# A change to a kernel

A Trainium2 kernel in raw Bass. Each change is traced through the code before it is run; then its result is given, and at the end why.

## The inputs

From the reference program:

~~~python
kernel_name = 'mk_conv_preact_d2_conv_nhwc768_r2_d5494c'
~~~

The reference program's inputs, by name, type and shape:

~~~text
x: float32 [32, 14, 14, 384]
L0_conv_Wx: float32 [1152, 384]
L0_conv_bx: float32 [1152]
L0_conv_Wh: float32 [1152, 384]
L0_conv_bh: float32 [1152]
L0_conv_Wp: float32 [384, 384]
L1_conv_in_proj_w: float32 [384, 384]
L1_conv_conv_w: float32 [192, 1, 3, 3]
L1_conv_conv_b: float32 [192]
L1_conv_x_proj_w: float32 [4, 56, 192]
L1_conv_dt_projs_w: float32 [4, 192, 24]
L1_conv_dt_projs_b: float32 [4, 192]
L1_conv_A_logs: float32 [768, 16]
L1_conv_Ds: float32 [768]
L1_conv_out_norm_g: float32 [192]
L1_conv_out_norm_b: float32 [192]
L1_conv_out_proj_w: float32 [384, 192]
~~~

## The kernel

This version passes the check below. Parts that the changes do not touch are left out, as marked.

~~~python
from contextlib import ExitStack
import concourse.bass as bass
from concourse import mybir
F32 = mybir.dt.float32
BF16 = mybir.dt.bfloat16
ALU = mybir.AluOpType
ACT = mybir.ActivationFunctionType
B, H, W, C = 32, 14, 14, 384
T = H * W
KC = C // 128
R_BANK, Z_BANK, N_BANK = 0, 2, 4
NJ = 4
CJ = C // NJ
SEQ = KC * B
G3 = 3 * CJ
GN = 12
GT = GN // KC
PAIRS = B // 2
DI = C // 2
N = 16
R = 24
K4 = 4
T2 = 2 * T
TC = 3 * T
GRP = 12
GC = 4 * T
RING = 6
HALF_C = GC // 2
DEC = 3
KS = (0, 2, 1, 3)
CHUNK = 16 * T
EPS = 1e-5
UNROLL = 32
A_LOG_MAX = 88.72
P_CW, P_CB, P_DTB, P_AL, P_DS, P_G, P_B = 0, 9, 10, 14, 78, 82, 83
NP = 84
def build(nc, x_seq, x_pair, wx, wh, bx, bh, wp, win, par, xproj, dtproj, wout, out):
    x1_dram = nc.dram_tensor("x1_dram", [PAIRS, 128, KC * T2], F32)
    z_dram = nc.dram_tensor("z_dram", [PAIRS, 128, TC], F32)
    xc_dram = nc.dram_tensor("xc_dram", [PAIRS, 128, TC], F32)
    b_by_state = nc.dram_tensor("b_by_state", [K4, N, 2, T], F32)
    b_by_image = nc.dram_tensor("b_by_image", [K4, 2, N, T], F32)
    with ExitStack() as ctx:
        def sb(name, shape, dt=F32):
            return ctx.enter_context(nc.sbuf_tensor(name, shape, dt))
        def sem(name):
            return ctx.enter_context(nc.semaphore(name))
        arena = sb("arena", [128, T * SEQ])
# ... lines 49 to 52 left out
        par01 = sb("par01", [128, NP])
        par2 = sb("par2", [128, NP])
# ... lines 55 to 58 left out
        ident = sb("ident", [128, 128])
# ... lines 60 to 62 left out
        wout01 = sb("wout01", [128, C])
        wout2 = sb("wout2", [128, 2, C])
        avg = sb("avg", [128, 6, 128])
        centring = sb("centring", [128, 6, 128])
# ... lines 67 to 96 left out
        x1 = sb("x1", [128, KC, T2])
# ... lines 98 to 104 left out
        ps = ctx.enter_context(nc.psum_tensor("ps", [128, 8, 512], F32))
        seq = arena[:, :].rearrange("p (c t) -> p c t", t=T)
        used = [0]
        def carve(cols):
            a = arena[:, used[0]:used[0] + cols]
            used[0] += cols
            return a
# ... lines 112 to 127 left out
        z_fin = carve(TC)
        y_hw = carve(TC)
        y_wh = carve(TC)
        yc = carve(TC)
        ysq = carve(TC)
        rs = carve(TC)
        o_sb = xhat[:, :, :]
# ... lines 135 to 152 left out
        def conv_taps(eng, i, taps):
            for tap in taps:
                for pad, conv, rows, table, step in convs:
                    win_ = pad[:, tap // 3:tap // 3 + rows, tap % 3:tap % 3 + W]
                    dst = conv[:, 0:rows, :]
                    wv = table[:, P_CW + tap:P_CW + tap + 1]
                    if tap == 0:
                        ins = eng.tensor_scalar(dst, win_, wv, table[:, P_CB:P_CB + 1], ALU.mult, ALU.add)
                    else:
                        eng.wait_ge(step, i * 9 + tap)
                        ins = eng.scalar_tensor_tensor(dst, win_, wv, dst, ALU.mult, ALU.add)
                    ins.then_inc(step, 1)
        def two_images(rows):
            return rows.rearrange("p (b r) w -> p b r w", b=2)[:, :, 0:H, :]
        def group_aps(g):
            if g < 8:
                return (lambda a: a[:, 0:T2].unsqueeze(1).broadcast_to([128, 2, T2]),
                        lambda bank: ps[:, bank:bank + 2, 0:T2],
                        lambda a: a.rearrange("p (m c) -> p m c", m=2))
            return (lambda a: a[:, T2:TC].unsqueeze(1).unsqueeze(1).broadcast_to([128, 2, 2, T]),
                    lambda bank: ps[:, bank:bank + 2, 0:T2].rearrange("p m (q t) -> p m q t", q=2),
                    lambda a: a.rearrange("p (m q t) -> p m q t", m=2, q=2))
        def half_cols(hf):
            return slice(hf * HALF_C, (hf + 1) * HALF_C)
        block = ctx.enter_context(nc.Block())
        PARAM_LOADS, LATE_LOADS = 6 + 2 * NJ, 8
        NQ = 4
        QUARTER = SEQ // NQ
        @block.sync
        def _(sp):
# ... lines 183 to 207 left out
            def load_x(i):
                sp.wait_ge(s["xin_ready"], i * 16)
                sp.dma_start(flat(x_in), dram(x_pair, i)).then_inc(s["xin_ready"], 16)
            def spill_z(i):
                sp.wait_ge(s["z_ready"], i * 2 + 2)
                sp.dma_start(dram(z_dram, i), z_out[:, :]).then_inc(s["z_spilled"], 16)
            def spill_xc(i):
                sp.wait_ge(s["xc_ready"], i * 2 + 2)
                sp.dma_start(dram(xc_dram, i), xc_out[:, :]).then_inc(s["xc_spilled"], 16)
            def spill_a(i):
                sp.wait_ge(s["x1_ready"], i + 1)
                sp.wait_ge(s["x1_spilled"], i * 16)
                sp.dma_start(dram(x1_dram, i), flat(x1)).then_inc(s["x1_spilled"], 16)
# ... lines 221 to 239 left out
            def spill_b(P, k):
                sp.wait_ge(s["xdbl_ready"], P * 2 + 2)
                for img in range(2):
                    sp.dma_start(b_by_state[k][:, img, :], xdbl[N * img:N * img + N, 0:T]).then_inc(s["b_spilled"], 16)
                sp.dma_start(b_by_image[k].rearrange("i n t -> (i n) t"), xdbl[0:2 * N, 0:T]).then_inc(s["b_spilled"], 16)
# ... lines 245 to 264 left out
            def fin_loads(i):
                sp.dma_start(z_fin, dram(z_dram, i)).then_inc(s["fin_z"], 16)
                sp.dma_start(flat(x1), dram(x1_dram, i)).then_inc(s["fin_x1"], 16)
            def next_x(i):
                sp.wait_ge(s["skipped"], i + 1)
                sp.dma_start(xc, dram(xc_dram, i + 1)).then_inc(s["xc_loaded"], 16)
            def store(i):
                sp.wait_ge(s["o_ready"], i * 3 + 3)
                sp.dma_start(dram(out, i), o_sb.rearrange("p a b -> p (a b)")).then_inc(s["out_stored"], 16)
            def pair(i, head, last):
                for st in range(K4):
                    ahead = not (last and st == K4 - 1)
                    P1, k1 = i * 4 + (st + 1), KS[(st + 1) % K4]
                    if ahead:
                        spill_b(P1, k1)
                        spread_b(P1, k1, 0)
                    if st == 1 and not last:
                        next_x(i)
                    if ahead:
                        spread_b(P1, k1, 1)
                    if st == 3 and not head:
                        store(i - 1)
                    if ahead:
                        spread_b(P1, k1, 2)
                    if st == 3:
                        if not head:
                            sp.wait_ge(s["out_stored"], i * 16)
                        fin_loads(i)
            pair(0, True, False)
            with nc.Fori(1, PAIRS - 1, engines=[sp.engine], hint_back_edge=True) as i:
                pair(i, False, False)
            pair(PAIRS - 1, False, True)
            store(PAIRS - 1)
            sp.wait_ge(s["out_stored"], 16 * PAIRS)
        @block.gpsimd
        def _(pool):
            pool.memset(dt_w[:, :, :, :], 0.0).then_inc(s["dt_w_clear"], 1)
            pool.memset(ident[:, :], 0.0).then_inc(s["ident0"], 1)
            pool.wait_ge(s["ident0"], 1)
            pool.affine_select(out=ident[:, :], in_=ident[:, :], compare_op=ALU.not_equal, fill=1.0, base=0,
                               pattern=[[-1, 128]], channel_multiplier=1).then_inc(s["ident_ready"], 1)
            g = gavg[:, :].rearrange("p (g i) -> p g i", i=GT)
            pool.memset(gavg[:, :], 1.0 / GN).then_inc(s["gavg_step"], 1)
# ... lines 308 to 329 left out
            def norm(t, p, first=False):
                if not first:
                    pool.wait_ge(s["x_ready"], t)
                pool.tensor_tensor(x_tmp[:, :], tok(t), gmean[:, :], ALU.subtract).then_inc(s["xs_tmp"], 1)
                pool.wait_ge(s["xs_tmp"], t + 1)
                if not first:
                    pool.wait_ge(s["xpart_done"], t - 1)
                pool.tensor_tensor(x_cur[:, p, :], x_tmp[:, :], grstd[:, :], ALU.mult).then_inc(s["x_ready"], 1)
            def tok(t):
                return seq[:, :, bass.ds(t, 1)].rearrange("p c o -> p (c o)") if not isinstance(t, int) else seq[:, :, t]
            def keep(t, p):
                pool.wait_ge(s["h_ready"], t + 2)
                pool.tensor_copy(tok(t), h_t[:, p, :]).then_inc(s["hist_done"], 1)
# ... lines 343 to 352 left out
            def rstd_c(i):
                pool.wait_ge(s["gn_step"], i * 8 + 7)
                pool.tensor_tensor(grstd[:, 0:2], gsum[:, 0:2], neg_half[:, 0:2], ALU.pow
                    ).then_inc(s["rstd_ready"], 1)
# ... lines 357 to 360 left out
            def resid_of(P, st):
                pool.wait_ge(s["xdbl_ready"], P * 2 + 2)
                pool.tensor_tensor(resid[0:96, :], xdbl[0:96, T:T2], bcs[st][0:96, :], ALU.subtract
                    ).then_inc(s["resid_ready"], 1)
            def low_parts(P, st):
                pool.wait_ge(s["mid_ready"], P * 2 + 2)
                pool.tensor_tensor(bcs[st][64:96, :], resid[64:96, :], midt[64:96, :], ALU.subtract
                    ).then_inc(s["parts_ready"], 1)
                pool.wait_ge(s["parts_ready"], P + 1)
# ... lines 370 to 387 left out
            def drive(P, st, g, G, early):
                dux, _, view = group_aps(g)
                b = st % 2
                if g == 0:
                    pool.wait_ge(s["du_ready"], P + 1)
                if g % 4 == 0:
                    pool.wait_ge(s[f"b_chunk{g // 4}"], P * 16 + 16 if g < 8 else P * 32 + 32)
                if not early:
                    pool.wait_ge(s["reduced"], G - (RING - 1))
                src = b_chunk[g // 4][:, g % 4 * GC:(g % 4 + 1) * GC]
                pool.tensor_tensor(view(hb[(st * GRP + g) % RING]), dux(du[b]), view(src), ALU.mult
                    ).then_inc(s["drive_ready"], 1)
            def normed(i):
                pool.wait_ge(s["rstd2_step"], i * 3 + 3)
                pool.tensor_tensor(ysq, yc, rs, ALU.mult).then_inc(s["norm_step"], 1)
            def gated(i):
                pool.wait_ge(s["affine_done"], i * 2 + 2)
                pool.wait_ge(s["fin_z"], i * 16 + 16)
                pool.tensor_tensor(yc, ysq, z_fin, ALU.mult).then_inc(s["gated"], 1)
            pool.wait_ge(s["xc_loaded"], 16)
            resid_of(0, 0)
# ... lines 409 to 411 left out
            def pair(i, head, last):
                for st in range(K4):
                    P = i * 4 + st
                    P1, n1, k1 = i * 4 + (st + 1), (st + 1) % K4, KS[(st + 1) % K4]
                    ahead = not (last and st == K4 - 1)
                    for g in range(GRP):
                        drive(P, st, g, i * (K4 * GRP) + (st * GRP + g), head and st * GRP + g < RING)
                        if (st, g) == (2, 4) and not head:
                            normed(i - 1)
                        if (st, g) == (2, 7) and not head:
                            gated(i - 1)
                        if not ahead:
                            continue
                        if g == 4:
                            resid_of(P1, n1)
                        if g == 8:
                            pool.wait_ge(s["drive_ready"], i * (K4 * GRP) + (st * GRP + g + 1))
                            low_parts(P1, n1)
                        if g >= 10:
                            for n in (0, 1) if g == 10 else (2, 3):
                                delta_step(n, P1, k1, n1 % 2, head and st == 0)
            pair(0, True, False)
            with nc.Fori(1, PAIRS - 1, engines=[pool.engine], hint_back_edge=True) as i:
                pair(i, False, False)
            pair(PAIRS - 1, False, True)
            normed(PAIRS - 1)
            gated(PAIRS - 1)
        @block.vector
        def _(dve):
            dve.memset(h_nat[:, :], 0.0).then_inc(s["const_ready"], 1)
            dve.memset(h_t[:, 1, :], 0.0).then_inc(s["h_ready"], 1)
            dve.memset(blocks[:, :], 0.0).then_inc(s["blocks_ready"], 1)
            dve.wait_ge(s["blocks_ready"], 1)
            for j in range(NJ):
                dve.memset(blocks[32 * j:32 * j + 32, 32 * j:32 * j + 32], 1.0).then_inc(s["blocks_ready"], 1)
            dve.memset(bc_w[:, :, :, :, :], 0.0).then_inc(s["bcw_step"], 1)
            dve.memset(avg[:, :, :], 0.0).then_inc(s["setup_step"], 1)
            dve.wait_ge(s["setup_step"], 1)
            dve.memset(avg[:, 0, :], 1.0 / DI).then_inc(s["setup_step"], 1)
            dve.memset(avg[0:64, 1, :], 1.0 / DI).then_inc(s["setup_step"], 1)
            dve.memset(avg[64:128, 2, :], 1.0 / DI).then_inc(s["setup_step"], 1)
            dve.memset(avg[0:64, 3, 0:64], 1.0 / DI).then_inc(s["setup_step"], 1)
            dve.memset(avg[64:128, 3, 64:128], 1.0 / DI).then_inc(s["setup_step"], 1)
            dve.memset(wout2[64:128, 0, :], 0.0).then_inc(s["setup_step"], 1)
            dve.memset(wout2[0:64, 1, :], 0.0).then_inc(s["setup_step"], 1)
            dve.memset(avg[:, 4, 0:64], 1.0 / DI).then_inc(s["setup_step"], 1)
            dve.memset(avg[:, 5, 64:128], 1.0 / DI).then_inc(s["setup_step"], 1)
            for q in range(NQ):
                dve.wait_ge(s[f"xload{q}"], 16)
# ... lines 461 to 466 left out
            dve.wait_ge(s["a_gn"], 1)
            dve.tensor_reduce(gsum_b[:, :], by_image, mybir.AxisListType.X, ALU.add).then_inc(s["a_gn"], 1)
            dve.wait_ge(s["params_in"], 16 * PARAM_LOADS)
            for at, from_x, from_h in ((0, CJ, 0), (CJ, 2 * CJ, 2 * CJ), (2 * CJ, 0, None), (G3, None, CJ)):
# ... lines 471 to 571 left out
            def per_image(a):
                return a.rearrange("p (b k) h -> p b (k h)", b=2)
# ... lines 574 to 602 left out
            def variance(i):
                dve.wait_ge(s["g2_ready"], i + 1)
                dve.tensor_scalar(gsum[:, 0:2], ps[:, 7, 0:2], 1.0 / T, EPS, ALU.mult, ALU.add
                    ).then_inc(s["gn_step"], 1)
            def shift(i):
                dve.wait_ge(s["rstd_ready"], i + 1)
                dve.scalar_tensor_tensor(gmean[:, 0:2], gmean[:, 0:2], -1.0, grstd[:, 0:2], ALU.mult, ALU.mult
                                         ).then_inc(s["gn_step"], 1)
            def convolve(i, taps, first=False):
                if taps[0] == 0:
                    dve.wait_ge(s["pad_ready"], i * 2 + 2)
                    if not first:
                        dve.wait_ge(s["xc_ready"], i * 2)
                conv_taps(dve, i, taps)
# ... lines 617 to 621 left out
            def norm_and_convolve(i, first=False):
                add_and_stats(i)
                if not first:
                    convolve(i - 2, range(4, 6))
                deviations(i)
                if not first:
                    convolve(i - 2, range(6, 9))
                variance(i)
                convolve(i - 1, range(0, 2), first)
                shift(i)
                convolve(i - 1, range(2, 4))
# ... lines 633 to 639 left out
            def scan(st, g, hf, G):
# ... lines 641 to 646 left out
                if KS[st] < 2:
                    dve.tensor_tensor_scan(h, ps[:, bank, 0:HALF_C], h, 0.0, ALU.mult, ALU.add
                        ).then_inc(s["scan_done"], 1)
                else:
                    dve.tensor_tensor_scan(h[:, ::-1], ps[:, bank, 1:HALF_C + 1][:, ::-1], h[:, ::-1], 0.0, ALU.mult, ALU.add
                                           ).then_inc(s["scan_done"], 1)
            def read_out(st, g, G):
                _, bank, view = group_aps(g)
                h = view(hb[(st * GRP + g) % RING])
                dve.wait_ge(s["scan_done"], G * 2 + 2)
                dve.wait_ge(s["c_ready"], G + 1)
                dve.tensor_tensor(h, h, bank(3), ALU.mult).then_inc(s["readout_ready"], 1)
            def pair(i, head, last):
                for st in range(K4):
                    for g in range(GRP):
                        G = i * (K4 * GRP) + (st * GRP + g)
                        for hf in range(2):
                            scan(st, g, hf, G)
                        read_out(st, g, G)
            pair(0, True, False)
            with nc.Fori(1, PAIRS - 1, engines=[dve.engine], hint_back_edge=True) as i:
                pair(i, False, False)
            pair(PAIRS - 1, False, True)
        @block.scalar
        def _(act):
            act.wait_ge(s["params_in"], 16 * PARAM_LOADS)
            act.wait_ge(s["bcw_step"], 1)
            stage = x1[:, :, :].rearrange("p a b -> p (a b)")
            n56 = K4 * (R + 2 * N)
            for rows, tile, img, col in ((slice(0, 128), 0, 0, 0), (slice(0, 128), 1, 1, 0),
                                         (slice(0, 64), 2, 0, n56), (slice(64, 128), 2, 1, n56)):
                src = stage[rows, col:col + n56].rearrange("p (k m) -> p k m", k=K4)
                rn = rows.stop - rows.start
                for bc in range(2):
                    dst = bc_w[rows, :, bc, tile, 0:96].rearrange("p k (q m) -> p k q m", q=3)[:, :, :, N * img:N * img + N]
                    act.activation(dst, src[:, :, R + N * bc:R + N * bc + N].unsqueeze(2).broadcast_to([rn, K4, 3, N]), ACT.Copy
                                    ).then_inc(s["bcw_step"], 1)
                act.activation(bc_w[rows, :, img, tile, 96:96 + R], src[:, :, 0:R], ACT.Copy).then_inc(s["bcw_step"], 1)
            act.wait_ge(s["a_capped"], 4)
            act.activation(a01[:, :], a01[:, :], ACT.Exp).then_inc(s["a_exp"], 1)
            act.activation(a2[:, :], a2[:, :], ACT.Exp).then_inc(s["a_exp"], 1)
            act.preload_act_table_set("sqrt_and_others")
            act.wait_ge(s["a_gn"], 9)
            act.activation(gsum[:, :], gsum[:, :], ACT.Sqrt).then_inc(s["a_std"], 1)
            act.preload_act_table_set("sigmoid_and_others")
            def step(t, p):
                act.wait_ge(s["r_pre_ready"], t + 1)
                act.activation(r_gate[:, :], ps[:, R_BANK + p, 0:CJ], ACT.Sigmoid).then_inc(s["r_ready"], 1)
                act.wait_ge(s["z_pre_ready"], t + 1)
                act.activation(z_gate[:, :], ps[:, Z_BANK + p, 0:CJ], ACT.Sigmoid).then_inc(s["z_gate_ready"], 1)
                act.wait_ge(s["pre_ready"], t + 1)
                act.activation(cand[:, :], cand_pre[:, :], ACT.Tanh).then_inc(s["tanh_ready"], 1)
# ... lines 699 to 716 left out
            def conv_silu(i, first=False):
                if not first:
                    act.wait_ge(s["xc_spilled"], i * 16)
                act.wait_ge(s["conv2_step"], i * 9 + 9)
                act.activation(xc_out[:, T2:TC], conv2_out[:, :, :].rearrange("p h w -> p (h w)"), ACT.Silu
                    ).then_inc(s["xc_ready"], 1)
                act.wait_ge(s["conv01_step"], i * 9 + 9)
                act.activation(xc_out[:, 0:T2].rearrange("p (b h w) -> p b h w", b=2, h=H), two_images(conv01_out[:, :, :]), ACT.Silu
                    ).then_inc(s["xc_ready"], 1)
            def normalise(i, first=False):
                act.wait_ge(s["gn_step"], i * 8 + 8)
                if not first:
                    act.wait_ge(s["inproj_ready"], i)
                for b in range(2):
                    v = (slice(None), slice(0, KC), slice(b * T, b * T + T))
                    act.activation(xhat[v], x1[v], ACT.Identity, scale=grstd[:, b:b + 1], bias=gmean[:, b:b + 1]
                                   ).then_inc(s["xhat_ready"], 1)
# ... lines 734 to 747 left out
            def turn(i):
                act.wait_ge(s["xc_loaded"], i * 16 + 16)
                act.activation(xt.rearrange("p (r w h) -> p r h w", r=3, w=W),
                               xc.rearrange("p (r h w) -> p r h w", r=3, h=H), ACT.Copy
                                   ).then_inc(s["xt_ready"], 1)
            def read_bc(P, st, first=False):
                act.wait_ge(s["bc_ready"], P * 2 + 2)
                if not first:
                    act.wait_ge(s["dt_ready"], P * 2)
                    act.wait_ge(s["resid_ready"], P)
                    act.wait_ge(s["b_spilled"], P * 48)
                act.activation(xdbl[:, :], ps[:, 7, 0:T2], ACT.Copy).then_inc(s["xdbl_ready"], 1)
                act.activation(bcs[st][0:96, :], ps[0:96, 7, T:T2], ACT.Copy).then_inc(s["xdbl_ready"], 1)
            def mid_parts(P, st):
                act.wait_ge(s["resid_ready"], P + 1)
                act.activation(bcs[st][32:64, :], resid[32:64, :], ACT.Copy).then_inc(s["mid_ready"], 1)
                act.activation(midt[64:96, :], resid[64:96, :], ACT.Copy).then_inc(s["mid_ready"], 1)
            def softplus(P, k, part, first=False):
                act.wait_ge(s["dt_ready"], P * 2 + (part + 1))
                if not first and part == 0:
                    act.wait_ge(s["delta_ready"], P)
                lo, hi, table = ((0, T2, par01), (T2, TC, par2))[part]
                bias = table[:, P_DTB + k:P_DTB + k + 1]
                act.activation(soft[:, lo:hi], ps[:, 7, 0:hi - lo], ACT.Abs, bias=bias).then_inc(s["dt_read"], 1)
                act.activation(relu[:, lo:hi], ps[:, 7, 0:hi - lo], ACT.Relu, bias=bias).then_inc(s["dt_read"], 1)
            def series(P, part):
                if part == 0:
                    act.wait_ge(s["dt_read"], P * 4 + 4)
                    act.activation(soft, soft, ACT.Exp, scale=-1.0).then_inc(s["soft_step"], 1)
                    act.wait_ge(s["soft_step"], P * 4 + 1)
                    act.activation(lnp, soft, ACT.Copy, bias=1.0).then_inc(s["soft_step"], 1)
                else:
                    act.wait_ge(s["soft_step"], P * 4 + 2)
                    act.activation(rest, lnp, ACT.Copy, bias=-1.0).then_inc(s["soft_step"], 1)
                    act.wait_ge(s["soft_step"], P * 4 + 3)
                    act.activation(lnp, lnp, ACT.Ln).then_inc(s["soft_step"], 1)
            def decays(P, st, g, hf, H, early=False):
                k, b = KS[st], st % 2
# ... lines 786 to 790 left out
                if not early:
                    act.wait_ge(s["scan_done"], H - (DEC - 1))
                if g < 8:
                    src = delta[b][:, 0:T2].rearrange("p (r t) -> p r t", r=2)[:, :, lo:lo + T - 1]
# ... lines 795 to 801 left out
                ins.then_inc(s["decay_ready"], 1)
            def drain(i, end):
                act.wait_ge(s["reduced"], i * (K4 * GRP) + (48 if end else 24))
                for dst, bank, rows in (((y_wh if end else y_hw)[:, 0:T2], 5, 2), ((y_wh if end else y_hw)[:, T2:TC], 6, 1)):
                    src = ps[:, bank, 0:rows * T]
                    if end:
                        dst = dst.rearrange("p (r h w) -> p r h w", h=H, w=W)
                        src = src.rearrange("p (r w h) -> p r h w", w=W, h=H)
                    act.activation(dst, src, ACT.Copy).then_inc(s["y_drained"], 1)
            def centred(i, part):
                act.wait_ge(s["centred"], i * 2 + (part + 1))
                lo, hi = ((0, T2), (T2, TC))[part]
                act.activation(yc[:, lo:hi], ps[:, 7, 0:hi - lo], ACT.Copy).then_inc(s["yc_ready"], 1)
            def square(i):
                act.wait_ge(s["yc_ready"], i * 2 + 2)
                act.activation(ysq, yc, ACT.Square).then_inc(s["ysq_ready"], 1)
            def affine(i):
                act.wait_ge(s["norm_step"], i + 1)
                for lo, hi, table in ((0, T2, par01), (T2, TC, par2)):
                    act.activation(ysq[:, lo:hi], ysq[:, lo:hi], ACT.Identity, scale=table[:, P_G:P_G + 1], bias=table[:, P_B:P_B + 1]
                                   ).then_inc(s["affine_done"], 1)
            def result(i, oc):
                act.wait_ge(s["oproj_ready"], i * 3 + (oc + 1))
                act.activation(o_sb[:, oc, :], ps[:, 7, 0:T2], ACT.Copy).then_inc(s["o_ready"], 1)
            def log_var(i, part):
                act.wait_ge(s["var_ready"], i * 2 + (part + 1))
                lo, hi = ((0, T2), (T2, TC))[part]
                act.activation(rs[:, lo:hi], ps[:, 7, 0:hi - lo], ACT.Ln, bias=EPS).then_inc(s["rstd2_step"], 1)
            def rstd(i):
                act.wait_ge(s["rstd2_step"], i * 3 + 2)
                act.activation(rs, rs, ACT.Exp, scale=-0.5).then_inc(s["rstd2_step"], 1)
            def pair(i, head, last):
                for st in range(K4):
                    P1, n1, k1 = i * 4 + (st + 1), (st + 1) % K4, KS[(st + 1) % K4]
                    ahead = not (last and st == K4 - 1)
                    for g in range(GRP):
                        for hf in range(2):
                            H = i * (2 * K4 * GRP) + (2 * (st * GRP + g) + hf)
                            decays(i * 4 + st, st, g, hf, H, head and 2 * (st * GRP + g) + hf < DEC)
                        if g == 1:
                            if st == 0 and not head:
                                drain(i - 1, True)
                            if st == 2:
                                drain(i, False)
                        if ahead:
                            if g == 2:
                                softplus(P1, k1, 0)
                            if g == 3:
                                mid_parts(P1, n1)
                            if g == 4:
                                softplus(P1, k1, 1)
                            if g == 5:
                                series(P1, 0)
                            if g == 6:
                                series(P1, 1)
                        if not head:
                            if (st, g) in ((0, 6), (0, 8)):
                                centred(i - 1, g // 2 - 3)
                            if (st, g) == (0, 9):
                                square(i - 1)
                            if (st, g) in ((1, 6), (1, 8)):
                                log_var(i - 1, g // 2 - 3)
                            if (st, g) == (1, 9):
                                rstd(i - 1)
                            if (st, g) == (2, 2):
                                affine(i - 1)
                            if (st, g) in ((2, 8), (3, 6), (3, 8)):
                                result(i - 1, (g // 2 - 2) if st == 3 else 0)
                        if (st, g) == (3, 7) and not last:
                            act.wait_ge(s["du_ready"], i * 4 + 4)
                            turn(i + 1)
                        if g == 11 and not (last and st >= 2):
                            read_bc(i * 4 + (st + 2), (st + 2) % K4)
# ... lines 875 to 881 left out
            series(0, 0)
            series(0, 1)
            read_bc(1, 1)
            act.wait_ge(s["setup_step"], 14)
            act.wait_ge(s["d_zero"], 1)
            pair(0, True, False)
            with nc.Fori(1, PAIRS - 1, engines=[act.engine], hint_back_edge=True) as i:
                pair(i, False, False)
            pair(PAIRS - 1, False, True)
            drain(PAIRS - 1, True)
            for part in range(2):
                centred(PAIRS - 1, part)
            square(PAIRS - 1)
            for part in range(2):
                log_var(PAIRS - 1, part)
            rstd(PAIRS - 1)
            affine(PAIRS - 1)
            for oc in range(KC):
                result(PAIRS - 1, oc)
        @block.tensor
        def _(pe):
            def group_average(src, bank, cols, done):
                pe.matmul(ps[:, bank, 0:cols], gavg[:, :], src[:, 0:cols], start=True, stop=True).then_inc(done, 1)
            pe.wait_ge(s["gavg_step"], 3)
            pe.wait_ge(s["a_gn"], 2)
            group_average(gsum_b, 2, B, s["a_g1"])
            pe.wait_ge(s["a_gn"], 8)
            group_average(gsum_b, 3, B, s["a_g2"])
            def x_part(p):
                for bank, at, cols in ((R_BANK, 0, CJ), (Z_BANK, CJ, CJ), (N_BANK, 2 * CJ, 2 * CJ)):
                    pe.matmul(ps[:, bank + p, 0:cols], blocks[:, :], bias_parts[:, at:at + cols], start=True, stop=False)
                for bank, lo in ((R_BANK, CJ), (N_BANK, 0), (Z_BANK, 2 * CJ)):
                    for k in range(KC):
                        for j in range(NJ):
                            mm = pe.matmul(ps[32 * j:32 * j + 32, bank + p, 0:CJ], x_cur[:, p, 32 * k:32 * k + 32],
                                           wx_sb[:, k, j, lo:lo + CJ], start=False, stop=False)
                mm.then_inc(s["xpart_done"], 1)
            def h_part(p):
                for bank, at, lo, done in ((R_BANK, 0, 0, "r_pre_ready"), (N_BANK, CJ, CJ, "n_pre_ready"), (Z_BANK, 0, 2 * CJ, "z_pre_ready")):
                    for k in range(KC):
                        for j in range(NJ):
                            mm = pe.matmul(ps[32 * j:32 * j + 32, bank + p, at:at + CJ], h_t[:, 1 - p, 32 * k:32 * k + 32],
                                           wh_sb[:, k, j, lo:lo + CJ], start=False, stop=(k == KC - 1))
                    mm.then_inc(s[done], 1)
            pe.wait_ge(s["gru_weights_in"], 32)
            pe.wait_ge(s["blocks_ready"], 5)
# ... lines 928 to 930 left out
            x_part(0)
            def step(t, p, last=False):
                pe.wait_ge(s["h_ready"], t + 1)
                h_part(p)
                if not last:
                    pe.wait_ge(s["x_ready"], t + 2)
                    x_part(1 - p)
# ... lines 938 to 942 left out
            def y_proj(i, first=False):
                if not first:
                    pe.wait_ge(s["x1_ready"], i)
                for oc in range(KC):
                    for k in range(KC):
                        col = i * 2 + k * 32
                        rhs = seq[:, col:col + 2, :] if isinstance(i, int) else seq[:, bass.ds(col, 2), :]
                        mm = pe.matmul(ps[:, oc, 0:T2].rearrange("p (b t) -> p b t", b=2), wp_sb[:, k, oc * 128:(oc + 1) * 128],
                                       rhs, start=(k == 0), stop=(k == KC - 1))
                mm.then_inc(s["yproj_ready"], 1)
            def in_proj_whole(i, first=False):
                pe.wait_ge(s["xhat_ready"], i * 2 + 2)
                if not first:
                    pe.wait_ge(s["z_ready"], i * 2)
                    pe.wait_ge(s["pad_ready"], i * 2)
                for bank, lo in ((3, 0), (5, DI)):
                    for k in range(KC):
                        mm = pe.matmul(ps[:, bank, 0:T2], win_sb[:, k, lo:lo + 128], xhat[:, k, :], start=(k == 0), stop=(k == KC - 1))
                mm.then_inc(s["inproj_whole"], 1)
            def in_proj_halves(i):
                for col, lo in ((0, 128), (T, DI + 128)):
                    for k in range(KC):
                        for b in range(2):
                            mm = pe.matmul(ps[64 * b:64 * b + 64, 4, col:col + T], win_sb[:, k, lo:lo + 64],
                                           xhat[:, k, b * T:(b + 1) * T], start=(k == 0), stop=(k == KC - 1))
                mm.then_inc(s["inproj_ready"], 1)
            def mean_sums(i):
                pe.wait_ge(s["gn_step"], i * 8 + 1)
                group_average(gsum, 6, 2, s["g1_ready"])
            def var_sums(i):
                pe.wait_ge(s["gn_step"], i * 8 + 6)
                group_average(gsum, 7, 2, s["g2_ready"])
            pe.wait_ge(s["hist_done"], T)
            def project(i, first=False):
                y_proj(i)
                in_proj_whole(i - 1, first)
                mean_sums(i)
                in_proj_halves(i - 1)
                var_sums(i)
# ... lines 982 to 990 left out
            def bc_proj(i, k, bc):
                x = xt if k % 2 else xc
                if bc == 0:
                    pe.wait_ge(s["xc_loaded"], i * 16 + 16)
                    if k % 2:
                        pe.wait_ge(s["xt_ready"], i + 1)
                for tile in range(3):
                    mm = pe.matmul(ps[:, 7, bc * T:(bc + 1) * T], bc_w[:, k, bc, tile, :], x[:, tile * T:(tile + 1) * T],
                                   start=(tile == 0), stop=(tile == 2))
                mm.then_inc(s["bc_ready"], 1)
            def dt_proj(P, k, part):
                if part == 0:
                    pe.wait_ge(s["xdbl_ready"], P * 2 + 2)
                    pe.matmul(ps[:, 7, 0:T2], dt_w[:, k, 0, :], xdbl[:, :], start=True, stop=True
                        ).then_inc(s["dt_ready"], 1)
                else:
                    pe.wait_ge(s["dt_read"], P * 4 + 2)
                    pe.matmul(ps[:, 7, 0:T], dt_w[:, k, 1, :], xdbl[:, 0:T], start=True, stop=False)
                    pe.matmul(ps[:, 7, 0:T], dt_w[:, k, 2, :], xdbl[:, T:T2], start=False, stop=True
                        ).then_inc(s["dt_ready"], 1)
            def spread(g, b):
                rhs = bcs[b][0:96, :]
                for m in range(4):
                    n, kind = (2 * g + m // 2, m % 2) if g < 8 else (4 * (g - 8) + m, 2)
                    mm = pe.matmul(ps[:, 3 + m // 2, m % 2 * T:m % 2 * T + T], sel[:, n, kind, :], rhs, start=True, stop=True)
                mm.then_inc(s["c_ready"], 1)
            def reduce(st, g):
                h = hb[(st * GRP + g) % RING]
                runs = 2 if g < 8 else 4
                cols = GC // runs
                opens, closes = st % 2 == 0 and g in (0, 8), st % 2 == 1 and g in (7, 11)
                for m in range(runs):
                    mm = pe.matmul(ps[:, 5 if g < 8 else 6, 0:cols], ident[:, :], h[:, m * cols:(m + 1) * cols],
                                   start=(opens and m == 0), stop=(closes and m == runs - 1))
                mm.then_inc(s["reduced"], 1)
            def skip():
                pe.matmul(ps[:, 5, 0:T2], skip01[:, :], xc[:, 0:T2], start=False, stop=False)
                pe.matmul(ps[:, 6, 0:T], skip2[:, :], xc[:, T2:TC], start=False, stop=False).then_inc(s["skipped"], 1)
            def over_channels(weights, parts, part, done, opens=True, closes=True):
                mm = None
                for src in parts:
                    first, last = opens and src is parts[0], closes and src is parts[-1]
                    if part == 0:
                        pe.matmul(ps[:, 7, 0:T2], weights[:, 0, :], src[:, 0:T2], start=first, stop=False)
                        pe.matmul(ps[:, 7, 0:T], weights[:, 1, :], src[:, T2:TC], start=False, stop=False)
                        mm = pe.matmul(ps[:, 7, T:T2], weights[:, 2, :], src[:, T2:TC], start=False, stop=last)
                    else:
                        pe.matmul(ps[:, 7, 0:T], weights[:, 3, :], src[:, T2:TC], start=first, stop=False)
                        pe.matmul(ps[:, 7, 0:T], weights[:, 4, :], src[:, 0:T], start=False, stop=False)
                        mm = pe.matmul(ps[:, 7, 0:T], weights[:, 5, :], src[:, T:T2], start=False, stop=last)
                if closes:
                    mm.then_inc(done, 1)
            def centre_hw(i):
                pe.wait_ge(s["y_drained"], i * 4 + 4)
                over_channels(centring, (y_hw,), 0, s["centred"], closes=False)
            def centre_wh():
                over_channels(centring, (y_wh,), 0, s["centred"], opens=False)
            def centre_rest(i):
                pe.wait_ge(s["yc_ready"], i * 2 + 1)
                over_channels(centring, (y_hw, y_wh), 1, s["centred"])
            def var(i, part):
                if part == 0:
                    pe.wait_ge(s["ysq_ready"], i + 1)
                else:
                    pe.wait_ge(s["rstd2_step"], i * 3 + 1)
                over_channels(avg, (ysq,), part, s["var_ready"])
            def out_proj(i, oc):
                pe.wait_ge(s["gated"], i + 1)
                if oc:
                    pe.wait_ge(s["o_ready"], i * 3 + oc)
                c = slice(oc * 128, (oc + 1) * 128)
                pe.matmul(ps[:, 7, 0:T2], wout01[:, c], yc[:, 0:T2], start=True, stop=False)
                for b in range(2):
                    pe.matmul(ps[:, 7, b * T:(b + 1) * T], wout2[:, b, c], yc[:, T2:TC], start=False, stop=False)
            def residual(i, oc):
                if oc == 0:
                    pe.wait_ge(s["fin_x1"], i * 16 + 16)
                pe.matmul(ps[:, 7, 0:T2], ident[:, :], x1[:, oc, :], start=False, stop=True
                    ).then_inc(s["oproj_ready"], 1)
            def pair(i, head, last):
                for st in range(K4):
                    P = i * K4 + st
                    P1, k1 = i * K4 + (st + 1), KS[(st + 1) % K4]
                    ahead = not (last and st == K4 - 1)
                    for g in range(GRP):
                        G = i * (K4 * GRP) + (st * GRP + g)
                        opening = head and (st, g) == (0, 0)
                        if g == 0:
                            pe.wait_ge(s["parts_ready"], P + 1)
                        if not opening:
                            pe.wait_ge(s["readout_ready"], G)
                        spread(g, st)
                        if not opening:
                            if (st, g) == (0, 1) and not head:
                                pe.wait_ge(s["y_drained"], i * 4)
                            if (st, g) == (2, 1):
                                pe.wait_ge(s["y_drained"], i * 4 + 2)
                            reduce(*((st, g - 1) if g else ((st - 1) % K4, GRP - 1)))
                        if ahead and g == 0:
                            dt_proj(P1, k1, 0)
                        if ahead and g == 2:
                            dt_proj(P1, k1, 1)
                        if not head:
                            if (st, g) in ((0, 4), (1, 5), (2, 6), (3, 4)) and ahead:
                                pe.wait_ge(s["dt_read"], P1 * 4 + 4)
                            if (st, g) == (0, 4):
                                centre_hw(i - 1)
                            if (st, g) == (0, 5):
                                centre_wh()
                            if (st, g) == (0, 7):
                                centre_rest(i - 1)
                            if (st, g) in ((1, 5), (1, 7)):
                                var(i - 1, g // 2 - 2)
                            if (st, g) in ((2, 6), (3, 4), (3, 6)):
                                out_proj(i - 1, (g // 2 - 1) if st == 3 else 0)
                                residual(i - 1, (g // 2 - 1) if st == 3 else 0)
                        if g in (8, 9) and not (last and st >= 2):
                            if g == 8:
                                pe.wait_ge(s["dt_read"], P1 * 4 + 4)
                                if not head:
                                    if st == 0:
                                        pe.wait_ge(s["yc_ready"], (i - 1) * 2 + 2)
                                    if st == 1:
                                        pe.wait_ge(s["rstd2_step"], (i - 1) * 3 + 2)
                                    if st == 2:
                                        pe.wait_ge(s["o_ready"], (i - 1) * 3 + 1)
                                    if st == 3:
                                        pe.wait_ge(s["o_ready"], (i - 1) * 3 + 3)
                            bc_proj(i if st < 2 else i + 1, KS[(st + 2) % K4], g - 8)
                        if (st, g) == (0, 10):
                            skip()
            pe.wait_ge(s["bcw_step"], 13)
            pe.wait_ge(s["sel_step"], 13)
            pe.wait_ge(s["ident_ready"], 1)
            pe.wait_ge(s["gn_step"], 8 * PAIRS)
            pe.wait_ge(s["setup_step"], 14)
            pe.wait_ge(s["centring_step"], 3)
            pe.wait_ge(s["skip_step"], 2)
            for part in range(2):
                bc_proj(0, 0, part)
            for part in range(2):
                dt_proj(0, 0, part)
            pe.wait_ge(s["dt_read"], 4)
            for part in range(2):
                bc_proj(0, KS[1], part)
            pe.wait_ge(s["z_ready"], 2 * PAIRS)
            pe.wait_ge(s["pad_ready"], 2 * PAIRS)
            pair(0, True, False)
            with nc.Fori(1, PAIRS - 1, engines=[pe.engine], hint_back_edge=True) as i:
                pair(i, False, False)
            pair(PAIRS - 1, False, True)
            pe.wait_ge(s["readout_ready"], PAIRS * K4 * GRP)
            reduce(K4 - 1, GRP - 1)
            centre_hw(PAIRS - 1)
            centre_wh()
            centre_rest(PAIRS - 1)
            pe.wait_ge(s["yc_ready"], 2 * PAIRS)
            for part in range(2):
                var(PAIRS - 1, part)
            for oc in range(KC):
                if oc == 0:
                    pe.wait_ge(s["rstd2_step"], 3 * PAIRS)
                out_proj(PAIRS - 1, oc)
                residual(PAIRS - 1, oc)
def dram(t, i):
    return t[i] if isinstance(i, int) else t[bass.ds(i, 1), :, :].rearrange("o p c -> (o p) c")
def flat(t):
    return t[:, :, :].rearrange("p a b -> p (a b)")
def kernel(**inputs):
    import numpy as np
    import concourse.bacc as bacc
    from concourse.bass_utils import run_bass_kernel_spmd as run
    a = {k: np.asarray(v) for k, v in inputs.items()}
# ... lines 1164 to 1187 left out
    for name, v in lay.items():
        v = np.ascontiguousarray(v)
        arrays[name] = v
        args.append(nc.dram_tensor(name, v.shape, mybir.dt.from_np(v.dtype), kind="ExternalInput").ap())
    args.append(nc.dram_tensor("out_0", (PAIRS, 128, KC * T2), F32, kind="ExternalOutput").ap())
# ... lines 1193 to 1197 left out
~~~

## The check

Each version is built for the chip and then run in the instruction-level simulator with its race detector on. The run must end, and the outputs must be finite and agree with the reference within bounds. A version can fail by a data race, a semaphore race, a deadlock, NaN or inf, wrong values, a read of memory that it has not written, or a refusal by the build. The simulator fills memory that was never written with NaN and refuses most reads of bytes that still belong to an earlier tile.

## Change 1, to the kernel above

~~~diff
--- before.py
+++ after.py
@@ -294,8 +294,10 @@
             with nc.Fori(1, PAIRS - 1, engines=[sp.engine], hint_back_edge=True) as i:
                 pair(i, False, False)
             pair(PAIRS - 1, False, True)
-            store(PAIRS - 1)
-            sp.wait_ge(s["out_stored"], 16 * PAIRS)
+            for oc in range(KC):
+                sp.wait_ge(s["o_ready"], (PAIRS - 1) * 3 + oc + 1)
+                sp.dma_start(out[PAIRS - 1][:, oc * T2:(oc + 1) * T2], o_sb[:, oc, :]).then_inc(s["out_stored"], 16)
+            sp.wait_ge(s["out_stored"], 16 * (PAIRS - 1 + KC))
         @block.gpsimd
         def _(pool):
             pool.memset(dt_w[:, :, :, :], 0.0).then_inc(s["dt_w_clear"], 1)
@@ -434,8 +436,6 @@
             with nc.Fori(1, PAIRS - 1, engines=[pool.engine], hint_back_edge=True) as i:
                 pair(i, False, False)
             pair(PAIRS - 1, False, True)
-            normed(PAIRS - 1)
-            gated(PAIRS - 1)
         @block.vector
         def _(dve):
             dve.memset(h_nat[:, :], 0.0).then_inc(s["const_ready"], 1)
@@ -667,6 +667,15 @@
             with nc.Fori(1, PAIRS - 1, engines=[dve.engine], hint_back_edge=True) as i:
                 pair(i, False, False)
             pair(PAIRS - 1, False, True)
+            END = PAIRS - 1
+            dve.wait_ge(s["fin_z"], PAIRS * 16)
+            for part, (lo, hi, table) in enumerate(((0, T2, par01), (T2, TC, par2))):
+                dve.wait_ge(s["rstd2_step"], END * 3 + 2 * part + 2)
+                dve.scalar_tensor_tensor(ysq[:, lo:hi], yc[:, lo:hi], table[:, P_G:P_G + 1], rs[:, lo:hi], ALU.mult, ALU.mult
+                                         ).then_inc(s["norm_step"], 1)
+                dve.wait_ge(s["norm_step"], END + part + 1)
+                dve.scalar_tensor_tensor(yc[:, lo:hi], ysq[:, lo:hi], table[:, P_B:P_B + 1], z_fin[:, lo:hi], ALU.add, ALU.mult
+                                         ).then_inc(s["gated"], 1)
         @block.scalar
         def _(act):
             act.wait_ge(s["params_in"], 16 * PARAM_LOADS)
@@ -808,10 +817,10 @@
                         dst = dst.rearrange("p (r h w) -> p r h w", h=H, w=W)
                         src = src.rearrange("p (r w h) -> p r h w", w=W, h=H)
                     act.activation(dst, src, ACT.Copy).then_inc(s["y_drained"], 1)
-            def centred(i, part):
+            def centred(i, part, bank=7):
                 act.wait_ge(s["centred"], i * 2 + (part + 1))
                 lo, hi = ((0, T2), (T2, TC))[part]
-                act.activation(yc[:, lo:hi], ps[:, 7, 0:hi - lo], ACT.Copy).then_inc(s["yc_ready"], 1)
+                act.activation(yc[:, lo:hi], ps[:, bank, 0:hi - lo], ACT.Copy).then_inc(s["yc_ready"], 1)
             def square(i):
                 act.wait_ge(s["yc_ready"], i * 2 + 2)
                 act.activation(ysq, yc, ACT.Square).then_inc(s["ysq_ready"], 1)
@@ -820,13 +829,13 @@
                 for lo, hi, table in ((0, T2, par01), (T2, TC, par2)):
                     act.activation(ysq[:, lo:hi], ysq[:, lo:hi], ACT.Identity, scale=table[:, P_G:P_G + 1], bias=table[:, P_B:P_B + 1]
                                    ).then_inc(s["affine_done"], 1)
-            def result(i, oc):
+            def result(i, oc, bank=7):
                 act.wait_ge(s["oproj_ready"], i * 3 + (oc + 1))
-                act.activation(o_sb[:, oc, :], ps[:, 7, 0:T2], ACT.Copy).then_inc(s["o_ready"], 1)
-            def log_var(i, part):
+                act.activation(o_sb[:, oc, :], ps[:, bank, 0:T2], ACT.Copy).then_inc(s["o_ready"], 1)
+            def log_var(i, part, bank=7):
                 act.wait_ge(s["var_ready"], i * 2 + (part + 1))
                 lo, hi = ((0, T2), (T2, TC))[part]
-                act.activation(rs[:, lo:hi], ps[:, 7, 0:hi - lo], ACT.Ln, bias=EPS).then_inc(s["rstd2_step"], 1)
+                act.activation(rs[:, lo:hi], ps[:, bank, 0:hi - lo], ACT.Ln, bias=EPS).then_inc(s["rstd2_step"], 1)
             def rstd(i):
                 act.wait_ge(s["rstd2_step"], i * 3 + 2)
                 act.activation(rs, rs, ACT.Exp, scale=-0.5).then_inc(s["rstd2_step"], 1)
@@ -888,16 +897,19 @@
             with nc.Fori(1, PAIRS - 1, engines=[act.engine], hint_back_edge=True) as i:
                 pair(i, False, False)
             pair(PAIRS - 1, False, True)
-            drain(PAIRS - 1, True)
-            for part in range(2):
-                centred(PAIRS - 1, part)
-            square(PAIRS - 1)
-            for part in range(2):
-                log_var(PAIRS - 1, part)
-            rstd(PAIRS - 1)
-            affine(PAIRS - 1)
+            END = PAIRS - 1
+            halves = ((0, T2), (T2, TC))
+            drain(END, True)
+            for part, (lo, hi) in enumerate(halves):
+                centred(END, part, (7, 3)[part])
+                act.wait_ge(s["yc_ready"], END * 2 + part + 1)
+                act.activation(ysq[:, lo:hi], yc[:, lo:hi], ACT.Square).then_inc(s["ysq_ready"], 1)
+            for part, (lo, hi) in enumerate(halves):
+                log_var(END, part, (7, 3)[part])
+                act.wait_ge(s["rstd2_step"], END * 3 + 2 * part + 1)
+                act.activation(rs[:, lo:hi], rs[:, lo:hi], ACT.Exp, scale=-0.5).then_inc(s["rstd2_step"], 1)
             for oc in range(KC):
-                result(PAIRS - 1, oc)
+                result(END, oc, oc)
         @block.tensor
         def _(pe):
             def group_average(src, bank, cols, done):
@@ -1026,18 +1038,18 @@
             def skip():
                 pe.matmul(ps[:, 5, 0:T2], skip01[:, :], xc[:, 0:T2], start=False, stop=False)
                 pe.matmul(ps[:, 6, 0:T], skip2[:, :], xc[:, T2:TC], start=False, stop=False).then_inc(s["skipped"], 1)
-            def over_channels(weights, parts, part, done, opens=True, closes=True):
+            def over_channels(weights, parts, part, done, opens=True, closes=True, bank=7):
                 mm = None
                 for src in parts:
                     first, last = opens and src is parts[0], closes and src is parts[-1]
                     if part == 0:
-                        pe.matmul(ps[:, 7, 0:T2], weights[:, 0, :], src[:, 0:T2], start=first, stop=False)
-                        pe.matmul(ps[:, 7, 0:T], weights[:, 1, :], src[:, T2:TC], start=False, stop=False)
-                        mm = pe.matmul(ps[:, 7, T:T2], weights[:, 2, :], src[:, T2:TC], start=False, stop=last)
+                        pe.matmul(ps[:, bank, 0:T2], weights[:, 0, :], src[:, 0:T2], start=first, stop=False)
+                        pe.matmul(ps[:, bank, 0:T], weights[:, 1, :], src[:, T2:TC], start=False, stop=False)
+                        mm = pe.matmul(ps[:, bank, T:T2], weights[:, 2, :], src[:, T2:TC], start=False, stop=last)
                     else:
-                        pe.matmul(ps[:, 7, 0:T], weights[:, 3, :], src[:, T2:TC], start=first, stop=False)
-                        pe.matmul(ps[:, 7, 0:T], weights[:, 4, :], src[:, 0:T], start=False, stop=False)
-                        mm = pe.matmul(ps[:, 7, 0:T], weights[:, 5, :], src[:, T:T2], start=False, stop=last)
+                        pe.matmul(ps[:, bank, 0:T], weights[:, 3, :], src[:, T2:TC], start=first, stop=False)
+                        pe.matmul(ps[:, bank, 0:T], weights[:, 4, :], src[:, 0:T], start=False, stop=False)
+                        mm = pe.matmul(ps[:, bank, 0:T], weights[:, 5, :], src[:, T:T2], start=False, stop=last)
                 if closes:
                     mm.then_inc(done, 1)
             def centre_hw(i):
@@ -1119,6 +1131,10 @@
                             bc_proj(i if st < 2 else i + 1, KS[(st + 2) % K4], g - 8)
                         if (st, g) == (0, 10):
                             skip()
+                        if last and (st, g) == (3, 10):
+                            pe.wait_ge(s["o_ready"], i * 3)
+                            pe.wait_ge(s["y_drained"], i * 4 + 2)
+                            over_channels(centring, (y_hw,), 0, s["centred"], closes=False)
             pe.wait_ge(s["bcw_step"], 13)
             pe.wait_ge(s["sel_step"], 13)
             pe.wait_ge(s["ident_ready"], 1)
@@ -1139,19 +1155,32 @@
             with nc.Fori(1, PAIRS - 1, engines=[pe.engine], hint_back_edge=True) as i:
                 pair(i, False, False)
             pair(PAIRS - 1, False, True)
+            END = PAIRS - 1
+            def open_with_x1(oc):
+                pe.matmul(ps[:, oc, 0:T2], ident[:, :], x1[:, oc, :], start=True, stop=False)
+            pe.wait_ge(s["fin_x1"], PAIRS * 16)
+            pe.wait_ge(s["scan_done"], PAIRS * K4 * GRP * 2)
+            open_with_x1(0)
             pe.wait_ge(s["readout_ready"], PAIRS * K4 * GRP)
             reduce(K4 - 1, GRP - 1)
-            centre_hw(PAIRS - 1)
-            centre_wh()
-            centre_rest(PAIRS - 1)
-            pe.wait_ge(s["yc_ready"], 2 * PAIRS)
+            over_channels(centring, (y_hw,), 1, s["centred"], closes=False, bank=3)
+            pe.wait_ge(s["y_drained"], PAIRS * 4)
+            over_channels(centring, (y_wh,), 0, s["centred"], opens=False)
+            over_channels(centring, (y_wh,), 1, s["centred"], opens=False, bank=3)
+            open_with_x1(1)
+            pe.wait_ge(s["ysq_ready"], END + 2)
             for part in range(2):
-                var(PAIRS - 1, part)
+                over_channels(avg, (ysq,), part, s["var_ready"], bank=(7, 3)[part])
+            open_with_x1(2)
+            pe.wait_ge(s["gated"], END + 1)
             for oc in range(KC):
-                if oc == 0:
-                    pe.wait_ge(s["rstd2_step"], 3 * PAIRS)
-                out_proj(PAIRS - 1, oc)
-                residual(PAIRS - 1, oc)
+                pe.matmul(ps[:, oc, 0:T2], wout01[:, oc * 128:(oc + 1) * 128], yc[:, 0:T2], start=False, stop=False)
+            pe.wait_ge(s["gated"], END + 2)
+            for oc in range(KC):
+                for b in range(2):
+                    mm = pe.matmul(ps[:, oc, b * T:(b + 1) * T], wout2[:, b, oc * 128:(oc + 1) * 128], yc[:, T2:TC],
+                                   start=False, stop=True)
+                mm.then_inc(s["oproj_ready"], 1)
 def dram(t, i):
     return t[i] if isinstance(i, int) else t[bass.ds(i, 1), :, :].rearrange("o p c -> (o p) c")
 def flat(t):
~~~

### Trace

1. The diff, hunk by hunk.
   - sync: the last `store` becomes three DMAs of `o_sb[:, oc, :]`, gated by `o_ready` 46, 47, 48; the final `out_stored` wait becomes 16 * 18 = 288.
   - gpsimd: the last `normed` and `gated` are removed.
   - vector: an epilogue over two column parts writes `ysq` and `yc`, and increments `norm_step` and `gated`.
   - scalar: `centred`, `result` and `log_var` gain a bank argument; the epilogue runs by halves, with banks 7 and 3, then 0, 1 and 2 for results.
   - tensor: `over_channels` gains a bank; the part 0 `y_hw` centring moves into the last pair at (3, 10).
   - tensor epilogue: x1 opens banks 0, 1 and 2; centring and variance use banks 7 and 3; output projections follow in two sweeps.

2. Output DMAs. Could `out_stored` be met too early? Pairs 0 to 14 give 15 * 16 = 240, and three DMAs give 48 more, so 288 is the total; the only wait on it is for the full total. The Trainium skill's DMA page says an intermediate count shows nothing about which bytes landed; no intermediate count is used here. Each DMA waits for its own `o_ready` from `result(END, oc, oc)`: 45 + oc + 1. Sound.

3. The early centring at (3, 10), i = 15. It opens bank 7 with `start=True`. Is bank 7 still in use? `bc_proj` is skipped by `not (last and st >= 2)`, and `dt_proj` by `ahead` at st 3. The last users are `out_proj(14, 2)` and `residual(14, 2)` at (3, 6), read by `result(14, 2)`. `pe.wait_ge(s["o_ready"], i * 3)` asks for 45, which is after that read. `y_drained` at 62 means `drain(15, False)` has written all of `y_hw`. `closes=False` adds no increment to `centred`. For a cycle: ACT reaches that result after the decays of g = 8, needing scans only up to about g = 7; nothing there needs PE's g = 11. Closed.

4. Banks 0 to 2. `open_with_x1(0)` starts bank 0 after `scan_done` 16 * 4 * 12 * 2 = 1536, every scan. Part of `scan` and `decays` is left out, so the exact decay bank is not printed, but `DEC = 3` fits banks 0 to 2, and with all scans finished no decay value is still to be read. `fin_x1` 256 covers the x1 load, issued after `out_stored` 240, so the previous `o_sb` has also been stored before ACT rewrites it. Each start clears only its own bank, so the three groups do not disturb each other. Closed.

5. Bank 3. Its earlier use is `spread` with read-out on banks 3 and 4. PE waits for `readout_ready` 768 before `over_channels(..., 1, ..., closes=False, bank=3)`. Then `y_drained` 64 precedes both `y_wh` calls, and `centred` goes 30 → 31 → 32. ACT waits for 31 with bank 7 and 32 with bank 3. Counts agree.

6. Square and variance on PE. ACT makes `yc_ready` 31, squares `[0:T2]`, then 32, and squares `[T2:TC]`; `ysq_ready` goes from 15 to 17. PE waits for END + 2 = 17, so both halves are written and both banks have been read by `centred` before the variance reopens them. Closed for RAW, and for the reopening of banks 7 and 3.

7. `rstd2_step` counts. Base 45. `log_var` part 0 makes 46; the wait is 45 + 1 = 46; the Exp makes 47; `log_var` part 1 makes 48; the wait is 48; the Exp makes 49. DVE waits for 47 and 49. ACT is the only incrementer, so each count has one meaning.

8. `norm_step` and `gated` now have two incrementers. Pool gives 15 of each. PE's `out_proj(14, ...)` waited for `gated` 15 long before, and DVE's first new increment follows `rstd2_step` 47, which follows that chain. The DVE waits are 16 and 17, PE's are 16 and 17. No ambiguity. The removed Pool blocks leave no orphan: `affine(END)` is gone with them, and the `fin_z` wait is now on DVE at 256.

9. DVE arithmetic and operands. `(yc * gamma) * rs`, then `(ysq + beta) * z_fin`: the same mathematics as before, all in SBUF over 128 partitions, starting in one quadrant. The read of `ysq` after its write on the same engine has a `norm_step` wait, which the Trainium skill's VectorE page requires for a same-engine read-after-write. Fine.

10. WAR on `ysq`. DVE part 0 overwrites `ysq[:, 0:T2]`. Who still reads those columns? PE's variance loop is `for part in range(2): over_channels(avg, (ysq,), part, s["var_ready"], bank=(7, 3)[part])`. Part 0 reads `src[:, 0:T2]` and `src[:, T2:TC]`. Part 1 reads `src[:, T2:TC]`, then `src[:, 0:T]` with `weights[:, 4, :]` and `src[:, T:T2]` with `weights[:, 5, :]`. So part 1 reads all of `ysq[:, 0:T2]`.

11. Is DVE part 0 ordered after those part 1 matmuls? Its waits are `fin_z` 256 and `rstd2_step` 47. The 47 comes from ACT's Exp of part 0, which waited for 46, from `log_var(END, 0)`, which waited for `var_ready` 31. That value is incremented by the last matmul of PE's part 0. The part 1 matmuls stand after it in PE's queue and signal only `var_ready` 32, which ACT consumes in `log_var(END, 1)`, after the Exp that made 47. Nothing therefore orders the part 1 reads of `ysq[:, 0:T2]` with DVE's write. In the old code `normed` waited for `i * 3 + 3`, after both `log_var` calls, which ordered it.

12. Could another edge close it? DVE's in-order queue carries its own scans and read-outs, all before the variance, and the waits above. The `readout_ready` path runs from DVE to PE, the wrong way. `gated` also runs from DVE to PE. The overlap may be harmless in time, but time is not an order. DVE part 1 on `ysq[:, T2:TC]` waits for 49, hence `var_ready` 32, and is ordered.

13. The remaining places. DVE writing `yc[:, 0:T2]` comes after ACT's squares, since `ysq_ready` 17 precedes the variance. Output sweeps: `gated` 16 before the `wout01` matmuls, 17 before the `wout2` ones; `oproj_ready` 46 to 48 match `result`. The waits and counts of both are sound.

14. Forecast: counts and values come out right and no deadlock is seen. The fault found is the unordered pair in steps 10 and 11: PE's part 1 variance reading `ysq[:, 0:T2]` against DVE's part 0 write of the same columns. With the race detector on, a data race is expected.

Verdict before the run: it fails with a data race (chance of passing: 7 in 100).

### Result

The version failed with a data race.

~~~text
RaceCondition: Single-core race (core 0)
WRITE(arena) without proper synchronization with prior op READ(arena) which is PE instruction #21363, but this WRITE is only synchronized with PE instructions through #21361.
Prior Instruction I-7004 :  PE Matmult out=[dt.float32@ps_set+1536:[[4096, 128], [1, 196]]] in=[dt.float32@arena_set+17150:[[18816, 128], [1, 196]], dt.float32@avg_set+512:[[768, 128], [1, 128]]] start_tensor_calc=False stop_tensor_calc=False tile_size=(128, 128) tile_position=(0, 0) 
Current Instruction I-3396 : DVE TensorScalarPtr wait:S[rstd2_step]>=47 out=[dt.float32@arena_set+17150:[[18816, 128], [1, 392]]] in=[dt.float32@arena_set+16562:[[18816, 128], [1, 392]], dt.float32@par01_set+82:[[84, 128], [1, 1]], dt.float32@arena_set+17738:[[18816, 128], [1, 392]]] op0=AluOpType.mult reverse0=False op1=AluOpType.mult reverse1=False apply_transpose=False is_tensor_scalar_addr=False is_scalar_tensor_tensor=True is_tensor_tensor_scan=False negate_second_output=False  update:S[norm_step]++1
~~~

## Why change 1 failed

Another version passed the same check. Against the failing version:

~~~diff
--- before.py
+++ after.py
@@ -671,10 +671,10 @@
             dve.wait_ge(s["fin_z"], PAIRS * 16)
             for part, (lo, hi, table) in enumerate(((0, T2, par01), (T2, TC, par2))):
                 dve.wait_ge(s["rstd2_step"], END * 3 + 2 * part + 2)
-                dve.scalar_tensor_tensor(ysq[:, lo:hi], yc[:, lo:hi], table[:, P_G:P_G + 1], rs[:, lo:hi], ALU.mult, ALU.mult
+                dve.scalar_tensor_tensor(y_hw[:, lo:hi], yc[:, lo:hi], table[:, P_G:P_G + 1], rs[:, lo:hi], ALU.mult, ALU.mult
                                          ).then_inc(s["norm_step"], 1)
                 dve.wait_ge(s["norm_step"], END + part + 1)
-                dve.scalar_tensor_tensor(yc[:, lo:hi], ysq[:, lo:hi], table[:, P_B:P_B + 1], z_fin[:, lo:hi], ALU.add, ALU.mult
+                dve.scalar_tensor_tensor(yc[:, lo:hi], y_hw[:, lo:hi], table[:, P_B:P_B + 1], z_fin[:, lo:hi], ALU.add, ALU.mult
                                          ).then_inc(s["gated"], 1)
         @block.scalar
         def _(act):
@@ -1179,7 +1179,7 @@
             for oc in range(KC):
                 for b in range(2):
                     mm = pe.matmul(ps[:, oc, b * T:(b + 1) * T], wout2[:, b, oc * 128:(oc + 1) * 128], yc[:, T2:TC],
-                                   start=False, stop=True)
+                                   start=False, stop=(b == 1))
                 mm.then_inc(s["oproj_ready"], 1)
 def dram(t, i):
     return t[i] if isinstance(i, int) else t[bass.ds(i, 1), :, :].rearrange("o p c -> (o p) c")
~~~

The message names DVE's first epilogue write, `ysq[:, 0:T2]`, waiting on `rstd2_step` 47. The prior read is a PE matmul at the same arena address, 17150, 196 columns, with `avg` offset 512. That is `weights[:, 4, :]` in the part 1 branch of `over_channels(avg, (ysq,), ...)`, with output in bank 3.

Part 1 of the variance reads the part 0 columns too. The count 47 comes from ACT's part 0 Exp, after `log_var` part 0, after `var_ready` 31, which PE's last part 0 matmul (#21361) gives. The named read is #21363, two matmuls later; only `var_ready` 32 covers it, and ACT takes that after 47. The original `normed` waited for `i * 3 + 3`, after both `log_var` calls.

The rule, from the code and the message: a write needs a wait covering every earlier read on another engine. In the repair DVE writes `y_hw`, whose PE reads all precede the part 0 variance in the queue; the Trainium skill's TensorE page says matmuls complete in program order. That cures the race. `stop=(b == 1)` has no part in it.

On a chip the hazard is real; harm is not run.

The trace in hindsight. Steps 10 and 11 decided it: the part 1 reads of `ysq[:, 0:T2]` and the chain from 47 back only to `var_ready` 31, as the message confirms. Step 2 is false in "the only wait on it is for the full total": `sp.wait_ge(s["out_stored"], i * 16)` in `pair` also waits on `out_stored`, with 240 for i = 15. It is harmless, since 240 is then all that has been issued. Step 4 rested in part on the left-out `scan` and `decays`. The passing run is consistent with the counts and bank reuse closed in steps 3 to 8, though it settles nothing about the chip.

To carry over. When an epilogue is split into column halves to overlap engines, check whether a later half's matmuls still read the earlier half's columns, and that the in-place write waits for the last such read rather than for its own half's signal.
